# A change to a kernel

A Trainium2 kernel in raw Bass. Each change is traced through the code before it is run; then its result is given, and at the end why.

## The inputs

From the reference program:

~~~python
kernel_name = 'mk_flamingo_gated_d2_seqx_r8_cdb7c4'
~~~

The reference program's inputs, by name, type and shape:

~~~text
x: float32 [64, 128, 128]
ctx_1024: float32 [64, 120, 128]
mask_BxS2_if1: int32 [64, 120]
g_xattn: float32 [2]
g_ffn: float32 [2]
L0_xattn_ln_gamma: float32 [128]
L0_xattn_ln_beta: float32 [128]
L0_xattn_W_in: float32 [128, 1024]
L0_xattn_W_out: float32 [1024, 128]
L0_xattn_b_out: float32 [128]
L0_ffn_Wg_s: float32 [256, 128]
L0_ffn_Wu_s: float32 [256, 128]
L0_ffn_Wd_s: float32 [128, 256]
L0_ffn_Wg: float32 [8, 256, 128]
L0_ffn_Wu: float32 [8, 256, 128]
L0_ffn_Wd: float32 [8, 128, 256]
L0_ffn_Wr: float32 [8, 128]
L0_ffn_rb: float32 [8]
L1_xattn_Wq: float32 [128, 1024]
L1_xattn_bq: float32 [1024]
L1_xattn_Wk: float32 [128, 1024]
L1_xattn_bk: float32 [1024]
L1_xattn_Wv: float32 [128, 1024]
L1_xattn_bv: float32 [1024]
L1_xattn_Wo: float32 [1024, 128]
L1_xattn_bo: float32 [128]
L1_ffn_gate_w: float32 [8, 128]
L1_ffn_correction_bias: float32 [8]
L1_ffn_Wg: float32 [8, 128, 64]
L1_ffn_Wu: float32 [8, 128, 64]
L1_ffn_Wd: float32 [8, 64, 128]
L1_ffn_Wg_s: float32 [128, 64]
L1_ffn_Wu_s: float32 [128, 64]
L1_ffn_Wd_s: float32 [64, 128]
~~~

## The kernel

This version passes the check below. Parts that the changes do not touch are left out, as marked.

~~~python
from contextlib import ExitStack
import concourse.bass as bass
from concourse import mybir
F32 = mybir.dt.float32
F32R = mybir.dt.float32r
I32 = mybir.dt.int32
ALU = mybir.AluOpType
ACT = mybir.ActivationFunctionType
AX_X = mybir.AxisListType.X
B, S, D = 64, 128, 128
SC = 120
H, DH = 16, 64
# ... lines 13 to 15 left out
G = B // NB
T = NB * S
TC = NB * SC
E = 8
# ... lines 20 to 35 left out
L0B_LATE = 2
QM = 5
KT_EARLY = 5
XB = 256
REGION = B * S + XB
XN = B * S * 2 // XB + E
N_DUMP = 11
X_TRIP, X_RING = 12, 4
X_TRIPS = XN // X_TRIP
NT = XN + 5
DUMP = 100
ROWS = E * REGION + (DUMP + 2 - B * S * 2 // XB) * XB
A_JOBS = {"L0A": 2 + MT, "KT": 2 * NB, "F0": 3, "F0K": 3 + 2 * NB, "XF": 1, "X": 2 * X_TRIP, "QA": 2 + 2 * QM,
          "QB": 2 * (MT - QM), "L1": BLK + 2 * NB - D_HALVES, "R1": 1, "F1": U1}
D_JOBS = {"L0A": 2 * NB, "Q": 1, "L0B": BLK + 2 * NB, "F0": 2, "F0K": 2, "F0Y": 1, "X": 2 * X_TRIP, "XL": 1,
          "QA": QM - 2, "QB": 2 * NB - QM + 2 + EARLY, "L1": BLK - EARLY + D_HALVES, "F1": U1 + 2 * (U1 - 1) + 1}
M_JOBS = {"KT": 2, "L0B": 1, "F0": 1, "F0K": 3, "F0Y": 1, "L1": 1, "R1": 1}
LN1 = {"stat": NB, "aggr": NB, "rstd": 2}
RAISED = {
    "N": {"stat": 2 * NB, "aggr": 2 * NB, "rstd": 9, "xn0": 2 * NB, "x_in": 16, "c_in": 16},
    "L0A": {"vsq": NB, "kn2": NB, "qsq": MT, "nrm": 1, "hi": 2, "lo": 2},
    "KT": {"vs": NB, "nrm": 7, "logs": 2},
    "Q": {"scr": 16, "xb": 1},
    "L0B": LN1 | {"xn1": NB, "tanh": BLK, "zq_in": 16 * BLK // RING, "ab_in": 32 * NB},
    "F0": {"gate": 1},
# ... lines 61 to 67 stand in the diff
    "QB": {"rmax": 2 * EARLY},
    "L1": LN1 | {"xn3": NB, "rmax": 2 * (BLK - EARLY), "exp": BLK, "rsum": BLK, "pnorm": BLK},
    "R1": {"lo": 1, "gate1": 1, "route1": 20},
    "F1": {"out": 16, "added": 3 * 2 * (U1 - 1)},
}
RAISED["F0K"] = RAISED["F0"] | RAISED["KT"]
for _s in ("XF",):
    RAISED[_s] = {}
for _s in RAISED:
    RAISED[_s] = RAISED[_s] | {"a_full": A_JOBS.get(_s, 0), "a_done": A_JOBS.get(_s, 0),
                               "d_full": D_JOBS.get(_s, 0), "d_done": D_JOBS.get(_s, 0),
                               "m_full": M_JOBS.get(_s, 0), "m_done": M_JOBS.get(_s, 0)}
SECTIONS = [
    (1, [("N", 0), ("L0A", 0), ("KT", 0), ("Q", 0)]),
    (G - 1, [("N", 1), ("L0B", 0), ("L0A", 1), ("F0K", 0), ("Q", 1), ("F0Y", 0), ("W", 0)]),
    (1, [("L0B", G - 1), ("F0", G - 1), ("F0Y", G - 1), ("W", G - 1), ("RT", 0), ("XF", 0)]),
    (X_TRIPS, [("X", 0)]),
    (1, [("XL", 0), ("G", 0), ("QA", 0), ("QB", 0)]),
    (G - 1, [("G", 1), ("L1", 0), ("QA", 1), ("R1", 0), ("QB", 1), ("F1", 0)]),
    (1, [("L1", G - 1), ("R1", G - 1), ("F1", G - 1)]),
]
OPEN, ATTN0, ROUTED, EXPERTS, TURN, ATTN1, CLOSE = range(len(SECTIONS))
def raised(stages, sem):
    return sum(RAISED[s].get(sem, 0) for s, _ in stages)
for _trips, _stages in SECTIONS:
# ... lines 93 to 112 left out
    def __call__(self, sem, k=0):
        n = self.so_far(sem) + k
        each = raised(self.stages, sem)
        return self.t * each + n if self.trips > 1 and each else n
def run_stages(eng, programs):
    for section, (trips, stages) in enumerate(SECTIONS):
        if trips == 1:
            for n, (stage, d) in enumerate(stages):
                programs.get(stage, nothing)(d, At(section, n, 0))
        else:
            with eng.Fori(0, trips) as t:
                for n, (stage, d) in enumerate(stages):
                    programs.get(stage, nothing)(t + d, At(section, n, t))
# ... lines 126 to 131 left out
def kt_job(at, j):
    if at.stage() == "KT":
        return j
    return 1 + j if j < KT_EARLY else 3 + j
def g0_job(at, half):
    return (1 + KT_EARLY if at.stage() == "F0K" else 1) + half
# ... lines 138 to 157 left out
def flamingo_kernel(nc, x, ctx_in, mask, g_xattn, g_ffn, ln_gamma, ln_beta, w_in, w_out, b_out,
                    w0g, w0u, w0d, w0r, r0b, wq, bq, wk, bk, wv, bv, wo, bo,
                    w1r, c1b, w1g, w1u, w1d, w1gs, w1us, w1ds, out, scratch):
    with ExitStack() as ctx:
        def sb(name, shape, dt=F32):
            return ctx.enter_context(nc.sbuf_tensor(name, shape, dt))
        def sem(name):
            return ctx.enter_context(nc.semaphore(name))
# ... lines 166 to 193 left out
        before = sb("before", [128, E, E])
# ... lines 195 to 197 left out
        zeros = sb("zeros", [128, D])
        passed = sb("passed", [128, 4])
# ... lines 200 to 219 left out
        xn = {k: sb(f"xn_{k}", [128, NB, D]) for k in ("L0A", "F0", "L1")}
# ... lines 221 to 250 left out
        xs_in = sb("xs_in", [128, X_RING, 2, D])
        ws = sb("ws", [128, X_RING, 3, I0])
        xsT = sb("xsT", [128, 2, XB])
        ys_sb = sb("ys_sb", [128, X_RING, 2, D])
        hid_x = pT_hid[:].rearrange("p (r h t) -> p r h t", r=4, h=2)
        table = sb("table", [128, 2, NT], I32)
        ends = sb("ends", [128, E], I32)
# ... lines 258 to 295 left out
        n_blocks = sb("n_blocks", [128, E])
        blocks_before = sb("blocks_before", [128, E + 1])
        shift = sb("shift", [128, E + 1])
        expert_of = sb("expert_of", [128, NT])
        row_of = sb("row_of", [128, NT])
        cw1 = sb("cw1", [128, NB, E])
        PA = ctx.enter_context(nc.psum_tensor("PA", [128, A_BANKS, 512], F32))
        PD = ctx.enter_context(nc.psum_tensor("PD", [128, D_BANKS, 512], F32))
        PM = ctx.enter_context(nc.psum_tensor("PM", [128, 512], F32))
        w_proj = sem("w_proj")
        w_attn0 = sem("w_attn0")
        w_small = sem("w_small")
        w_ffn0 = sem("w_ffn0")
        w_attn1 = sem("w_attn1")
        w_ffn1 = sem("w_ffn1")
        const = sem("const")
        w_hi, w_lo = sem("w_hi"), sem("w_lo")
        hi_ready, lo_ready = sem("hi_ready"), sem("lo_ready")
        gated = sem("gated")
        scaled = sem("scaled")
        bvb = sem("bvb")
        bias1_full = sem("bias1_full")
        a_full, a_done = sem("a_full"), sem("a_done")
        d_full, d_done = sem("d_full"), sem("d_done")
        m_full, m_done = sem("m_full"), sem("m_done")
# ... lines 321 to 327 stand in the diff
        ys_stored = [sem(f"ys_stored{i}") for i in range(X_RING)]
        ys_last = sem("ys_last")
        g_loaded, y_loaded, comb, back_ready = sem("g_loaded"), sem("y_loaded"), sem("comb"), sem("back_ready")
        stat, aggr, rstd = sem("stat"), sem("aggr"), sem("rstd")
        xn0_ready, xn1_ready, xn2_ready, xn3_ready = sem("xn0_ready"), sem("xn1_ready"), sem("xn2_ready"), sem("xn3_ready")
        vsq_ready, kn2_ready = sem("vsq_ready"), sem("kn2_ready")
        qsq_ready = sem("qsq_ready")
        nrm, logs, scr_written = sem("nrm"), sem("logs"), sem("scr_written")
        zq_loaded = [sem(f"zq_loaded{i}") for i in range(RING)]
        ab_loaded = [sem(f"ab_loaded{i}") for i in range(2)]
        vs_ready, tanh_ready = sem("vs_ready"), sem("tanh_ready")
        xb_ready = sem("xb_ready")
        mask_ready = sem("mask_ready")
        rmax, exp_ready, rsum, pnorm = sem("rmax"), sem("exp_ready"), sem("rsum"), sem("pnorm")
        route, gate_ready, route1, gate1_ready = sem("route"), sem("gate_ready"), sem("route1"), sem("gate1_ready")
        added = sem("added")
        out_written = sem("out_written")
        x_g = x.rearrange("(g b) s d -> g s b d", b=NB)
        c_g = ctx_in.rearrange("(g b) s d -> g s b d", b=NB)
        out_g = out.rearrange("(g b) s d -> g s b d", b=NB)
        mask_g = mask.rearrange("(g b) s -> g (b s)", b=NB)
        xs = nc.dram_tensor("xs", (ROWS, D), F32, kind="Internal").ap()
        w0_all = nc.dram_tensor("w0_all", (E + 1, 128, 3, I0), F32, kind="Internal").ap()
        ys = nc.dram_tensor("ys", ((XN + 2) * XB, D), F32, kind="Internal").ap()
        x2_kept = nc.dram_tensor("x2_kept", (G, 128, NB, D), F32, kind="Internal").ap()
        pos_kept = nc.dram_tensor("pos_kept", (G, 128, 2 * NB), F32, kind="Internal").ap()
        sc_kept = nc.dram_tensor("sc_kept", (G, 128, 2, NB), F32, kind="Internal").ap()
# ... lines 355 to 372 left out
        def _(sp):
# ... lines 374 to 398 left out
            def s_q(g, at):
# ... lines 400 to 406 left out
                if at.section == OPEN:
                    for part, src in enumerate((w0g, w0u, w0d.rearrange("p u h d -> p u (h d)"))):
                        sp.dma_start(w0_all[:, :, part, :].rearrange("e p n -> p e n"), src).then_inc(w0_joined, 16)
# ... lines 410 to 417 left out
            zero_rows = zeros[:].unsqueeze(1).broadcast_to([128, 2, D])
# ... lines 419 to 438 left out
            def s_rt(g, at):
                sp.wait_ge(table_ready, at("table", 17))
                sp.wait_ge(moved, 1 + G)
                for e in range(E):
                    end = sp.value_load(ends[0:1, e:e + 1], min_val=0, max_val=ROWS - XB)
                    sp.dma_start(xs[bass.ds(end, XB), :].rearrange("(r p) d -> p r d", r=2), zero_rows).then_inc(padded, 16)
                sp.wait_ge(padded, 16 * (E + N_DUMP))
            def load_rows(entry, k):
                row = sp.value_load(table[0:1, 0, entry], min_val=0, max_val=ROWS - XB)
                sp.dma_start(xs_in[:, k % X_RING, :, :], xs[bass.ds(row, XB), :].rearrange("(r p) d -> p r d", r=2)
                             ).then_inc(xs_loaded[k % X_RING], 16)
            def store_rows(entry, k, done):
                sp.dma_start(ys_b[entry].rearrange("r p d -> p r d"), ys_sb[:, k % X_RING, :, :]).then_inc(done, 16)
            ys_b = ys.rearrange("(n r p) d -> n r p d", r=2, p=128)
            def s_xf(g, at):
                for k in range(3):
                    load_rows(slice(k + 2, k + 3), k)
            def s_x(g, at):
                for j in range(X_TRIP):
                    k = at.t * X_TRIP + j
                    sp.wait_ge(a_full, at("a_full", 2 * j - 2))
                    load_rows(bass.ds(k + 5, 1), j + 3)
                    sp.wait_ge(d_done, at("d_done", 2 * j))
                    store_rows(k, j - 2, ys_stored[(j - 2) % X_RING])
            def s_xl(g, at):
                sp.wait_ge(d_done, at("d_done", 1))
                for k in (XN - 2, XN - 1):
                    store_rows(k + 2, k, ys_last)
                sp.wait_ge(ys_last, 32)
                for k in range(X_RING):
                    sp.wait_ge(ys_stored[k], 16 + 16 * XN // X_RING)
            def s_g(g, at):
                sp.wait_ge(kept, 16 + 48 * G)
                if at.section == ATTN1:
                    sp.wait_ge(comb, at("comb"))
                    sp.wait_ge(mask_ready, at("mask"))
                    sp.wait_ge(a_done, at("a_done"))
                sp.dma_start(posg[:], pos_kept[g]).then_inc(g_loaded, 16)
                sp.dma_start(scg[:], sc_kept[g]).then_inc(g_loaded, 16)
                sp.dma_start(xg[:], x2_kept[g]).then_inc(g_loaded, 16)
                sp.dma_start(c_raw[:], c_g[g]).then_inc(craw_loaded, 16)
                sp.dma_start(mask_in[:], mask_g[g].rearrange("(a n) -> a n", a=1).broadcast_to([128, TC])).then_inc(mask_loaded, 16)
            def s_f1(g, at):
                sp.wait_ge(d_done, at("d_done", D_JOBS["F1"]))
                sp.dma_start(out_g[g], x3[:]).then_inc(out_written, 16)
            run_stages(sp, {"N": s_n, "L0A": s_l0a, "Q": s_q, "L0B": s_l0b, "W": s_w, "RT": s_rt, "XF": s_xf, "X": s_x,
                            "XL": s_xl, "G": s_g, "F1": s_f1})
            sp.wait_ge(out_written, 16 * G + 16)
            sp.wait_ge(scr_written, 16 * G)
        @block.gpsimd
        def _(pool):
            for tile, value in ((ident, 0.0), (causal, 0.0), (head_of, 0.0), (before, 1.0), (before4, 1.0),
                                (eps4, LN_EPS), (minus_half, -0.5), (w1d_sb, 0.0), (n2, 1.0)):
                pool.memset(tile[:], value).then_inc(const, 1)
            pool.memset(x3[:], 0.0).then_inc(out_written, 16)
            pool.wait_ge(const, 9)
            pool.affine_select(out=ident[:], in_=ident[:], compare_op=ALU.not_equal, fill=1.0, base=0,
                               pattern=[[-1, 128]], channel_multiplier=1).then_inc(const, 1)
            pool.affine_select(out=causal[:], in_=causal[:], compare_op=ALU.is_ge, fill=MASKED, base=0,
                               pattern=[[-1, SC]], channel_multiplier=1).then_inc(const, 1)
            pool.wait_ge(const, 11)
            by_head = head_of[:].rearrange("p g c -> p (g c)")
            pool.memset(by_head[0:64, 0::32 + 2], 1.0).then_inc(const, 1)
            pool.wait_ge(const, 12)
            pool.memset(by_head[64:128, 1::32 + 2], 1.0).then_inc(const, 1)
            pool.wait_ge(const, 13)
            pool.affine_select(out=before[:], in_=before[:], compare_op=ALU.is_ge, fill=0.0, base=-1,
                               pattern=[[1, E], [-1, E]], channel_multiplier=0).then_inc(const, 1)
            pool.affine_select(out=before4[:], in_=before4[:], compare_op=ALU.is_ge, fill=0.0, base=-1,
                               pattern=[[1, E // 2], [-1, E // 2]], channel_multiplier=0).then_inc(const, 1)
            pool.memset(earlier[:], 1.0).then_inc(const, 1)
            pool.memset(ones[:], 1.0).then_inc(const, 1)
            pool.memset(zeros[:], 0.0).then_inc(const, 1)
            pool.memset(below[:], 1.0).then_inc(const, 1)
            for e in range(E + 1):
                pool.memset(first_row[:, e:e + 1], float(e * REGION)).then_inc(const, 1)
            pool.memset(ys_sb[:], 0.0).then_inc(const, 1)
            pool.memset(ws[:, X_RING - 1, 2, :], 0.0).then_inc(const, 1)
# ... lines 517 to 524 stand in the diff
            pool.affine_select(out=below[:], in_=below[:], compare_op=ALU.is_ge, fill=0.0, base=-1,
                               pattern=[[1, E + 1], [-1, E]], channel_multiplier=0).then_inc(const, 1)
            pool.iota(expert_no[:], pattern=[[1, E + 1]], base=0, channel_multiplier=0,
                      allow_small_or_imprecise_dtypes=True).then_inc(const, 1)
            pool.iota(ramp[:], pattern=[[XB, B * S // XB]], base=0, channel_multiplier=0,
                      allow_small_or_imprecise_dtypes=True).then_inc(const, 1)
            pool.iota(block_no[:], pattern=[[1, NT]], base=-2, channel_multiplier=0,
                      allow_small_or_imprecise_dtypes=True).then_inc(const, 1)
            pool.wait_ge(const, N_CONST - 2)
            for k in range(2):
                pool.memset(block_no[:, k:k + 1], float(DUMP + k)).then_inc(const, 1)
            def rstd_of(at, k, n, src, dst, parts=128):
                pool.tensor_tensor(rst[0:parts, dst, :], src, eps4[0:parts, :], ALU.add).then_inc(rstd, 1)
                pool.wait_ge(rstd, at("rstd", k + 1))
                pool.tensor_tensor(rst[0:parts, dst, :], rst[0:parts, dst, :], minus_half[0:parts, :], ALU.pow).then_inc(rstd, 1)
            def p_n(g, at):
                if at.section == OPEN:
                    input_norms(at)
            def input_norms(at):
                pool.wait_ge(aggr, at("aggr", NB))
                rstd_of(at, 0, 2, mv[:, 0:NB, 1], 0)
                pool.wait_ge(rstd, at("rstd", 2))
                pool.tensor_tensor(rst[:, 1, :], rst[:, 0, :], rst[:, 0, :], ALU.mult).then_inc(rstd, 1)
                pool.wait_ge(rstd, at("rstd", 3))
                pool.tensor_tensor(rst[:, 1, :], rst[:, 1, :], mv[:, 0:NB, 1], ALU.mult).then_inc(rstd, 1)
# ... lines 550 to 558 left out
            def p_l0a(g, at):
# ... lines 560 to 562 left out
            def scale_values(at):
                pool.wait_ge(nrm, at("nrm", 7))
                for b in range(NB):
                    pool.wait_ge(a_full, at("a_full", kt_job(at, 2 * b + 1) + 1))
                    val = v_sb[:, b, :].rearrange("p (h d) -> p h d", h=H)
                    pool.tensor_tensor(val, val, rkh[:, b * H:(b + 1) * H].unsqueeze(2).broadcast_to([SC, H, DH]),
                                       ALU.mult).then_inc(vs_ready, 1)
            def p_kt(g, at):
                scale_values(at)
            def p_q(g, at):
                if at.section == ATTN0:
                    pool.wait_ge(d_done, at.coming("F0Y")("d_done", 1))
                pool.wait_ge(scaled, 2)
                pool.wait_ge(x_loaded, at("x_in"))
                pool.tensor_tensor(x1[:], x_in[:], bias0_sb[:].unsqueeze(1).broadcast_to([128, NB, D]), ALU.add).then_inc(xb_ready, 1)
            def p_l0b(g, at):
                if at.section == ATTN0:
                    input_norms(at.before())
                p_ln(at, 5)
            def p_w(g, at):
                pool.wait_ge(place, at("place"))
                pool.tensor_tensor(passed[:, 0:1], zeros[:, 0:1], zeros[:, 0:1], ALU.add)
                for k in range(2):
                    for b in range(NB):
                        pool.indirect_dma_start(xs, bass.IndirectOffsetOnAxis(pos[:, k * NB + b:k * NB + b + 1], 0),
# ... lines 588 to 608 stand in the diff
                pool.tensor_tensor(passed[:, 1:2], zeros[:, 0:1], zeros[:, 0:1], ALU.add)
                for k in range(2):
                    for b in range(NB):
                        pool.indirect_dma_start(yg[:, k, b, :], None, ys,
                                                bass.IndirectOffsetOnAxis(pos_y[:, k * NB + b:k * NB + b + 1], 0)).then_inc(y_loaded, 16)
            def combine(at):
                pool.wait_ge(y_loaded, at("y_in", 16 * 2 * NB))
                pool.wait_ge(g_loaded, at("g_in", 48))
                if at.section == ATTN1:
                    pool.wait_ge(xn2_ready, at("xn2"))
                for k in range(2):
                    pool.tensor_tensor(yg[:, k, :, :], yg[:, k, :, :], scg[:, k, :].unsqueeze(2).broadcast_to([128, NB, D]),
                                       ALU.mult).then_inc(comb, 1)
                pool.wait_ge(comb, at("comb", 1))
                pool.tensor_tensor(xc[:], xg[:], yg[:, 0, :, :], ALU.add).then_inc(comb, 1)
                pool.wait_ge(comb, at("comb", 3))
                pool.tensor_tensor(xc[:], xc[:], yg[:, 1, :, :], ALU.add).then_inc(comb, 1)
            def p_g(g, at):
                if at.section == TURN:
                    pool.wait_ge(ys_last, 32)
                    for k in range(X_RING):
                        pool.wait_ge(ys_stored[k], 16 + 16 * XN // X_RING)
                if at.section == TURN:
                    gather(at)
                    combine(at)
                    p_ln(at, 7)
            def p_qa(g, at):
                pool.wait_ge(scaled, 7)
                pool.wait_ge(m_done, at("m_done"))
                pool.wait_ge(comb, at("comb"))
                pool.tensor_tensor(x2[:], xc[:], bias1_sb[:].unsqueeze(1).broadcast_to([128, NB, D]), ALU.add).then_inc(xb_ready, 1)
            def p_l1(g, at):
                for n in range(BLK):
                    blk = er[:, n % RING, 0:HB * SC].rearrange("p (h k) -> p h k", h=HB)
                    pool.wait_ge(rsum, at("rsum", n + 1))
                    pool.tensor_tensor(blk, blk, rrc[:, n % RING, :].unsqueeze(2).broadcast_to([128, HB, SC]),
                                       ALU.mult).then_inc(pnorm, 1)
                    if n == 1 and at.section == ATTN1:
                        gather(at.before())
                    if n == 6 and at.section == ATTN1:
                        combine(at.before())
                    if n == 13 and at.section == ATTN1:
                        p_ln(at.before(), 7)
# ... lines 652 to 658 stand in the diff
            act.wait_ge(w_small, N_SMALL)
            nc.scalar.activation(gates[:], gates_in[:], ACT.Tanh).then_inc(gated, 1)
            act.wait_ge(w_proj, 16 * (4 + 2 * 2))
            for hi, lo, whole in PARTS:
                nc.scalar.activation(hi, whole, ACT.Copy).then_inc(w_hi, 1)
            def bank(at, k):
                act.wait_ge(a_full, at("a_full", k + 1))
                return PA[:, at.bank("a_done", A_BANKS, k), :]
            def inputs(at, k, **norm):
                width, hi, whole = ((T, xT[:], x_all), (TC, cT.rearrange("p b k -> p (b k)"), c_all))[k]
                src = bank(at, k)[:, 0:width]
                func = ACT.Identity if norm else ACT.Copy
                nc.scalar.activation(hi, src, func, **norm).then_inc(hi_ready, 1)
                nc.scalar.activation(whole, src, func, **norm).then_inc(a_done, 1)
            def a_l0a(g, at):
                if at.after("L0B"):
                    act.wait_ge(d_done, at.before()("d_done", s_job(BLK - RING + 1) + 1))
                for k in range(2):
                    inputs(at, k, bias=beta_sb[:, 0:1], scale=gamma_sb[:, 0:1])
                def square(b):
                    act.wait_ge(d_done, at("d_done", 2 * b + 2))
                    if b >= 1:
                        act.wait_ge(kn2_ready, at("kn2", b))
                    nc.scalar.activation(vsq[:], v_sb[:, b, :], ACT.Square).then_inc(vsq_ready, 1)
# ... lines 683 to 733 left out
                            row = er[:, n % RING, i * SC:(i + 1) * SC]
                            last = nc.scalar.activation(row, row, ACT.Exp, bias=nmx[:, n % RING, i:i + 1], scale=DH ** -0.5,
                                                        accum_out=rsm[:, n % RING, i:i + 1])
                        last.then_inc(exp_ready, 1)
                    if T_LAG <= s < BLK + T_LAG:
                        n = s - T_LAG
                        nc.scalar.activation(pT[:, n % P_RING, :, :], bank(at, t_job(n))[0:SC, :].rearrange(
                            "p (h q) -> p h q", h=HB), ACT.Copy).then_inc(a_done, 1)
                    if s >= AV_LAG + 2 * D_HALVES and (s - AV_LAG) % 2 == 0:
                        k = (s - AV_LAG) // 2
                        nc.scalar.activation(oT[:, k % 2, :, :], bank(at, ot_job(k)).rearrange("p (m q) -> p m q", m=NB),
                                             ACT.Copy).then_inc(a_done, 1)
            def a_f0(g, at):
                with_kt = at.stage() == "F0K"
                nc.scalar.activation(xTf, bank(at, 0), ACT.Copy).then_inc(a_done, 1)
                if with_kt:
                    for j in range(KT_EARLY - 1):
                        keys(at, kt_job(at, j), j)
                    log_norms(at)
                    keys(at, kt_job(at, KT_EARLY - 1), KT_EARLY - 1)
                for half in range(2):
                    nc.scalar.activation(sg[:, half, :], bank(at, g0_job(at, half)), ACT.Silu).then_inc(a_done, 1)
                act.wait_ge(m_done, at("m_done", M_JOBS[at.stage()]))
                nc.scalar.activation(gth[:], lgt[:], ACT.Tanh, scale=0.5).then_inc(gate_ready, 1)
# ... lines 758 to 767 stand in the diff
            def a_r1(g, at):
                nc.scalar.activation(cx_hi, bank(at, 0), ACT.Copy)
                nc.scalar.activation(xTf1, bank(at, 0), ACT.Copy).then_inc(a_done, 1)
            def a_f1(g, at):
                if at.after("R1"):
                    gate1(at.before())
                for j in range(U1):
                    if j >= 2:
                        act.wait_ge(d_done, at("d_done", u1_job(j - 2) + 1))
                    parts = 64 if j == 0 else 128
                    nc.scalar.activation(sg[0:parts, j % 2, :], bank(at, j)[0:parts, :], ACT.Silu).then_inc(a_done, 1)
            run_stages(act, {"L0A": a_l0a, "KT": a_kt, "F0K": a_f0, "L0B": a_l0b, "F0": a_f0, "XF": a_xf, "X": a_x, "QA": a_qa,
                             "QB": a_qb, "L1": a_l1, "R1": a_r1, "F1": a_f1})
        @block.vector
        def _(dve):
            for k, (hi, lo, whole) in enumerate(PARTS):
                dve.wait_ge(w_hi, k + 1)
                nc.vector.tensor_tensor(lo, whole, hi.bitcast(F32), ALU.subtract).then_inc(w_lo, 1)
            dve.wait_ge(const, N_CONST)
            dve.wait_ge(gated, 1)
            dve.wait_ge(w_attn0, 16)
            nc.vector.tensor_scalar(wout_sb[:], wout_sb[:], gates[:, 0:1], 0.5, ALU.mult, ALU.mult).then_inc(scaled, 1)
            nc.vector.tensor_scalar(bias0_sb[:], bias0_sb[:], gates[:, 0:1], None, ALU.mult).then_inc(scaled, 1)
            nc.vector.tensor_scalar(bias1_sb[:], bias1_sb[:], gates[:, 1:2], None, ALU.mult).then_inc(scaled, 1)
# ... lines 792 to 794 left out
            def scale_rest():
# ... lines 796 to 803 left out
                nc.vector.tensor_tensor(bias1_sb[:], PM[:, 0:D], bias1_sb[:], ALU.add).then_inc(scaled, 1)
            def bank(at, k):
                dve.wait_ge(d_full, at("d_full", k + 1))
# ... lines 807 to 818 left out
            def input_norms(at, step):
# ... lines 820 to 825 left out
                if step == 2:
                    dve.wait_ge(rstd, at("rstd", 7))
                    normalise(x_in, xn["L0A"], 0, 3, 128, xn0_ready)
# ... lines 829 to 841 left out
            def v_l0a(g, at):
                if at.section == OPEN:
                    lower_parts(at)
                def key_norms(b):
                    dve.wait_ge(vsq_ready, at("vsq", b + 1))
                    nc.vector.tensor_reduce(nw[0:SC, 1, b * H:(b + 1) * H],
                                            vsq[:].rearrange("p (h d) -> p h d", h=H), AX_X, ALU.add).then_inc(kn2_ready, 1)
                for j in range(2 * NB):
# ... lines 850 to 853 left out
                    if j == 1 and at.after("L0B"):
                        dve.wait_ge(moved, at("moved", 1))
# ... lines 856 to 868 left out
            def norm_roots(at):
# ... lines 870 to 876 left out
                nc.vector.scalar_tensor_tensor(qrow[:, 1, :], nw2[:, 0, :], 1.5, rn0[:, 0, :], ALU.add, ALU.mult).then_inc(nrm, 1)
                nc.vector.scalar_tensor_tensor(rkh[:], nw2[0:SC, 1, :], 1.5, rn0[0:SC, 1, :], ALU.add, ALU.mult).then_inc(nrm, 1)
                nc.vector.tensor_scalar(zk[:], lg2[0:SC, 1, :], 0.25, -HALF_LOG_COS_EPS, ALU.mult, ALU.add).then_inc(nrm, 1)
# ... lines 880 to 883 left out
            def residual(at, src, dst):
                dve.wait_ge(xb_ready, at("xb"))
                dve.wait_ge(m_full, at("m_full", 1))
                nc.vector.tensor_tensor(dst[:], PM[:].rearrange("p (b d) -> p b d", b=NB), src[:], ALU.add).then_inc(m_done, 1)
# ... lines 888 to 891 left out
            def v_l0b(g, at):
                dve.wait_ge(scaled, 3)
                for s in range(BLK + 4):
                    if s < BLK:
                        dve.wait_ge(tanh_ready, at("tanh", s + 1))
                        nc.vector.scalar_tensor_tensor(pT[:, s % P_RING, :, :].rearrange("p h q -> p (h q)"),
                                                       er[0:SC, s % RING, :], 1.0, bank(at, s_job(s))[0:SC, :],
                                                       ALU.add, ALU.mult).then_inc(d_done, 1)
# ... lines 900 to 906 left out
                if at.section == ATTN0:
                    lower_parts(at.coming("L0A"))
                residual(at, x1, x1)
                row_stats(at, 0, x1, 2 * NB, 128)
            def v_qa(g, at):
# ... lines 912 to 916 left out
                nc.vector.tensor_tensor(maskb, maskb, causal[:].unsqueeze(1).broadcast_to([128, NB, SC]),
                                        ALU.add).then_inc(mask_ready, 1)
# ... lines 919 to 934 left out
            def masked_scores(at, n):
# ... lines 936 to 939 left out
                nc.vector.tensor_tensor(blk, bank(at, s1_job(n))[:, 0:HB * SC].rearrange("p (h k) -> p h k", h=HB),
                                        maskb[:, n * HB // H, :].unsqueeze(1).broadcast_to([128, HB, SC]),
                                        ALU.add).then_inc(d_done, 1)
# ... lines 943 to 970 left out
            def places(at):
                dve.wait_ge(table_ready, 17)
# ... lines 973 to 979 left out
                nc.vector.tensor_reduce(back[:], above[:], AX_X, ALU.add).then_inc(back_ready, 1)
# ... lines 981 to 990 left out
            def ranks(done, name, at, k, scores, tri, n, beats, ties):
# ... lines 992 to 1001 left out
                nc.vector.tensor_reduce(rank[:, :, 0:n], beats, AX_X, ALU.add).then_inc(done, 1)
# ... lines 1003 to 1006 left out
            def router0(at):
                dve.wait_ge(gate_ready, at("gate"))
                nc.vector.tensor_scalar(prob[:], gth[:], 0.5, 0.5, ALU.mult, ALU.add).then_inc(route, 1)
# ... lines 1010 to 1012 left out
            def router1(at):
                dve.wait_ge(gate1_ready, at("gate1", 1))
                nc.vector.tensor_scalar(prob1[:], gth1[:], 0.5, 0.5, ALU.mult, ALU.add).then_inc(route1, 1)
                dve.wait_ge(route1, at("route1", 1))
                nc.vector.tensor_tensor(biased[:], prob1[:], c1b_sb[:].unsqueeze(1).broadcast_to([128, NB, E]),
                                        ALU.add).then_inc(route1, 1)
                dve.wait_ge(route1, at("route1", 2))
                nc.vector.tensor_tensor(gsum[:], pairs[:, :, :, 0], pairs[:, :, :, 1], ALU.add).then_inc(route1, 1)
# ... lines 1021 to 1028 left out
            def router1_experts(at):
# ... lines 1030 to 1032 left out
                nc.vector.tensor_reduce(wsum[:], wsel[:], AX_X, ALU.add).then_inc(route1, 1)
                dve.wait_ge(route1, at("route1", 17))
                nc.vector.tensor_scalar(wrec[:], wsum[:], 1e-20, 1 / ROUTE_SCALE, ALU.add, ALU.mult).then_inc(route1, 1)
# ... lines 1036 to 1041 left out
            def v_f0(g, at):
                with_kt = at.stage() == "F0K"
                if at.after("L0B"):
                    dve.wait_ge(moved, at("moved", 1))
# ... lines 1046 to 1049 left out
                nc.vector.tensor_tensor(lgt[:], PM[:, 0:NB * E].rearrange("p (b e) -> p b e", b=NB),
                                        r0b_sb[:].unsqueeze(1).broadcast_to([128, NB, E]), ALU.add).then_inc(m_done, 1)
# ... lines 1052 to 1058 left out
            def v_f0y(g, at):
                router0(at)
                dve.wait_ge(kept, at("kept", 16))
                nc.vector.tensor_tensor(x2[:], bank(at, 0).rearrange("p (b d) -> p b d", b=NB), x1[:], ALU.add).then_inc(d_done, 1)
                dve.wait_ge(m_full, at("m_full", 1))
                nc.vector.tensor_tensor(spot[:], PM[:, 0:NB * E].rearrange("p (b e) -> p b e", b=NB),
                                        start_row[:].unsqueeze(1).broadcast_to([128, NB, E]), ALU.add).then_inc(place, 1)
                dve.wait_ge(place, at("place", 1))
                nc.vector.tensor_tensor(start_row[:], start_row[:], PM[:, NB * E:NB * E + E], ALU.add).then_inc(m_done, 1)
# ... lines 1068 to 1073 left out
                nc.vector.tensor_reduce(picked[:].rearrange("p k b -> p (k b)"), pick[:].rearrange("p k b e -> p (k b) e"),
                                        AX_X, ALU.add).then_inc(place, 1)
# ... lines 1076 to 1080 left out
            def v_rt(g, at):
                n = at("table")
                nc.vector.tensor_tensor(count[:], start_row[:], first_row[:, 0:E], ALU.subtract).then_inc(table_ready, 1)
                dve.wait_ge(table_ready, n + 1)
                full = room[:, 0:E * (B * S // XB)].rearrange("p (e n) -> p e n", e=E)
                nc.vector.tensor_tensor(full, count[:].unsqueeze(2).broadcast_to([128, E, B * S // XB]),
                                        ramp[:].unsqueeze(1).broadcast_to([128, E, B * S // XB]), ALU.is_gt).then_inc(table_ready, 1)
                dve.wait_ge(table_ready, n + 2)
                nc.vector.tensor_reduce(n_blocks[:], full, AX_X, ALU.add).then_inc(table_ready, 1)
                dve.wait_ge(table_ready, n + 3)
                lower = room[:, 512:512 + (E + 1) * E].rearrange("p (i j) -> p i j", i=E + 1)
                nc.vector.tensor_tensor(lower, below[:], n_blocks[:].unsqueeze(1).broadcast_to([128, E + 1, E]), ALU.mult).then_inc(table_ready, 1)
                dve.wait_ge(table_ready, n + 4)
                nc.vector.tensor_reduce(blocks_before[:], lower, AX_X, ALU.add).then_inc(table_ready, 1)
                dve.wait_ge(table_ready, n + 5)
                nc.vector.scalar_tensor_tensor(shift[:], blocks_before[:], float(-XB), first_row[:], ALU.mult, ALU.add).then_inc(table_ready, 1)
                past = room[:, 0:NT * E].rearrange("p (n e) -> p n e", n=NT)
                nc.vector.tensor_tensor(past, block_no[:].unsqueeze(2).broadcast_to([128, NT, E]),
                                        blocks_before[:, 1:E + 1].unsqueeze(1).broadcast_to([128, NT, E]), ALU.is_ge).then_inc(table_ready, 1)
                dve.wait_ge(table_ready, n + 7)
                nc.vector.tensor_reduce(expert_of[:], past, AX_X, ALU.add).then_inc(table_ready, 1)
                dve.wait_ge(table_ready, n + 8)
                mine = room[:, 1024:1024 + NT * (E + 1)].rearrange("p (n e) -> p n e", n=NT)
                nc.vector.tensor_tensor(mine, expert_of[:].unsqueeze(2).broadcast_to([128, NT, E + 1]),
                                        expert_no[:].unsqueeze(1).broadcast_to([128, NT, E + 1]), ALU.is_equal).then_inc(table_ready, 1)
                dve.wait_ge(table_ready, n + 9)
                nc.vector.tensor_tensor(mine, mine, shift[:].unsqueeze(1).broadcast_to([128, NT, E + 1]), ALU.mult).then_inc(table_ready, 1)
                dve.wait_ge(table_ready, n + 10)
                nc.vector.tensor_reduce(row_of[:], mine, AX_X, ALU.add).then_inc(table_ready, 1)
                dve.wait_ge(table_ready, n + 11)
                nc.vector.scalar_tensor_tensor(row_of[:], block_no[:], float(XB), row_of[:], ALU.mult, ALU.add).then_inc(table_ready, 1)
                dve.wait_ge(table_ready, n + 12)
                nc.vector.tensor_copy(table[:, 0, :], row_of[:]).then_inc(table_ready, 1)
                nc.vector.tensor_copy(table[:, 1, :], expert_of[:]).then_inc(table_ready, 1)
                nc.vector.tensor_copy(ends[:], start_row[:]).then_inc(table_ready, 1)
                nc.vector.tensor_tensor(step_of[:, 1:E], shift[:, 1:E], shift[:, 0:E - 1], ALU.subtract).then_inc(table_ready, 1)
                nc.vector.tensor_scalar(step_of[:, 0:1], shift[:, 0:1], float(-2 * XB), None, ALU.add).then_inc(table_ready, 1)
                scale_rest()
            def v_x(g, at):
                for j in range(X_TRIP):
# ... lines 1121 to 1123 left out
                    k = (j - 1) % X_RING
                    dve.wait_ge(ys_stored[k], at("ys_out", 16 + 16 * ((j - 1) // X_RING + (k >= 2))))
                    nc.vector.tensor_copy(ys_sb[:, k, :, :], bank(at, 2 * j + 1)[:, 0:2 * D].rearrange("p (r d) -> p r d", r=2)).then_inc(d_done, 1)
            def v_xl(g, at):
                k = (XN - 1) % X_RING
                dve.wait_ge(ys_stored[k], at("ys_out", 16))
# ... lines 1130 to 1135 left out
            def v_f1(g, at):
                for u in range(U1 + 1):
# ... lines 1138 to 1142 left out
                    if u == 1:
# ... lines 1144 to 1148 left out
                        nc.vector.tensor_tensor(x3[:], y, x3[:], ALU.add).then_inc(d_done, 1)
                    if u >= 2:
                        for part in range(2):
                            dve.wait_ge(d_done, at("d_done", y1_job(u - 2, part if u > 2 else 0) + 1))
                            y = bank(at, y1_job(u - 1, part)).rearrange("p (b e d) -> p b e d", b=2, e=2)
                            for r in range(2):
                                e = 2 * (u - 2) + r
                                for b in range(2):
                                    tile = x3[:, 2 * part + b, :]
                                    step = nc.vector.scalar_tensor_tensor(tile, y[:, b, r, :], cw1[:, 2 * part + b, e:e + 1],
                                                                          tile, ALU.mult, ALU.add)
# ... lines 1160 to 1164 left out
            run_stages(dve, {"N": v_n, "L0A": v_l0a, "KT": v_kt, "Q": v_q, "L0B": v_l0b, "F0": v_f0, "F0K": v_f0, "F0Y": v_f0y,
                             "RT": v_rt, "X": v_x, "XL": v_xl, "G": v_g, "QA": v_qa, "QB": v_qb, "L1": v_l1, "R1": v_r1, "F1": v_f1})
        @block.tensor
        def _(pe):
# ... lines 1169 to 1207 left out
            def values(at, job, weights, j):
                b, half = j // 2, j % 2
                cols = slice(half * 512, half * 512 + 512)
                product(d_bank(at, job)[0:SC, :], (cT[:, b, :], cT_lo[:, b, :]),
                        (weights[0][:, cols], weights[1][:, cols])).then_inc(d_full, 1)
            def t_l0a(g, at):
# ... lines 1214 to 1217 left out
                turn_tiles(at, 0, xn["L0A"], 128, S)
                pe.wait_ge(xn0_ready, at("xn0"))
                turn_tiles(at, 1, c_in, SC, SC)
                if at.after("L0B"):
                    finish_l0b(at.before())
                for m in range(MT):
                    rows = slice(m * 128, (m + 1) * 128)
# ... lines 1225 to 1247 left out
            def t_q(g, at):
                pe.wait_ge(nrm, at("nrm", -2))
                pe.transpose(d_bank(at, 0)[:, 0:128], qrow[:].rearrange("p a b -> p (a b)"), ident[:]).then_inc(d_full, 1)
# ... lines 1251 to 1274 left out
            def key_scores(k, even, odd):
                b = k // 2
                for i in range(HB):
                    t = HB * (k % 2) + i
                    cols = slice(i * S, (i + 1) * S)
                    up = pe.matmul(even[0:SC, cols], kT[0:64, b, t, :], qT[0:64, t, b * S:(b + 1) * S], start=True, stop=True)
                    low = pe.matmul(odd[0:SC, cols], kT[64:128, b, t, :], qT[64:128, t, b * S:(b + 1) * S], start=True, stop=True)
                up.then_inc(d_full, 1)
                low.then_inc(d_full, 1)
            def query_scores(k, even, odd):
                b = k // 2
                for i in range(HB):
                    t = HB * (k % 2) + i
                    cols = slice(i * SC, (i + 1) * SC)
                    up = pe.matmul(even[:, cols], qT[0:64, t, b * S:(b + 1) * S], kT[0:64, b, t, :], start=True, stop=True)
                    low = pe.matmul(odd[:, cols], qT[64:128, t, b * S:(b + 1) * S], kT[64:128, b, t, :], start=True, stop=True)
                up.then_inc(d_full, 1)
                low.then_inc(d_full, 1)
            def t_l0b(g, at):
                pe.wait_ge(scaled, 3)
                for s in range(BLK + 4):
# ... lines 1296 to 1305 left out
                    if s >= 3 and s % 2 == 1 and (s - 3) // 2 < 2 * NB:
# ... lines 1307 to 1309 left out
                        attention_out(dst, k).then_inc(d_full, 1)
# ... lines 1311 to 1332 left out
            def project_in(at, tiles):
                for m in tiles:
                    rows = slice(m * 128, (m + 1) * 128)
# ... lines 1336 to 1352 left out
            def t_l1(g, at):
                for s in range(EARLY, BLK + AV_LAG + 2):
# ... lines 1355 to 1374 left out
                    if s >= AV_LAG and s % 2 == 0 and (s - AV_LAG) // 2 < 2 * NB:
                        k = (s - AV_LAG) // 2
                        if k < D_HALVES:
                            dst = d_bank(at, ov_job(k))
                            pe.wait_ge(a_done, at("a_done", t_job(2 * k + 1) + 1))
                            attention_out(dst, k).then_inc(d_full, 1)
# ... lines 1381 to 1389 left out
            def t_f0(g, at):
                pe.wait_ge(scaled, 4)
                pe.wait_ge(xn1_ready, at("xn1"))
                with_kt = at.stage() == "F0K"
# ... lines 1394 to 1405 left out
                for half in range(2):
                    cols = slice(half * 128, half * 128 + 128)
                    pe.matmul(a_bank(at, g0_job(at, half)), w0g_sb[:, cols], xTf, start=True, stop=True).then_inc(a_full, 1)
                    pe.matmul(d_bank(at, half), w0u_sb[:, cols], xTf, start=True, stop=True).then_inc(d_full, 1)
# ... lines 1410 to 1412 left out
            def t_f0y(g, at):
# ... lines 1414 to 1419 left out
                last.then_inc(d_full, 1)
# ... lines 1421 to 1431 left out
            def turn_rows(at, job, k):
                dst = a_bank(at, job)
                for r in range(2):
                    last = pe.transpose(dst[:, r * 128:(r + 1) * 128], xs_in[:, k % X_RING, r, :], ident[:])
                last.then_inc(a_full, 1)
            def expert_out(at, job, k):
                dst = d_bank(at, job, job - (2 if at.stage() == "X" else 1))
                for r in range(2):
                    for half in range(2):
                        last = pe.matmul(dst[:, r * D:(r + 1) * D], hid_x[:, k % 4, half, r * 128:(r + 1) * 128],
                                         ws[:, k % X_RING, 2, half * D:(half + 1) * D], start=(half == 0), stop=(half == 1))
                last.then_inc(d_full, 1)
# ... lines 1444 to 1446 left out
            def t_x(g, at):
                for j in range(X_TRIP):
                    pe.wait_ge(ws_loaded[j % X_RING], at("ws_in", 16 * (j // X_RING + 1)))
                    gate, up = a_bank(at, 2 * j, 2 * j), d_bank(at, 2 * j)
                    for part, dst, full in ((0, gate, a_full), (1, up, d_full)):
                        for half in range(2):
                            last = pe.matmul(dst[:, half * XB:(half + 1) * XB], ws[:, j % X_RING, part, half * 128:half * 128 + 128],
                                             xsT[:, j % 2, :], start=True, stop=True)
                        last.then_inc(full, 1)
                    pe.wait_ge(xs_loaded[(j + 1) % X_RING], at("xs_in", 16 * ((j + 1) // X_RING + 1)))
                    turn_rows(at, 2 * j + 1, j + 1)
                    expert_out(at, 2 * j + 1, j - 1)
            def t_xl(g, at):
                expert_out(at, 0, XN - 1)
# ... lines 1461 to 1466 left out
            def t_f1(g, at):
                for u in range(U1 + 1):
                    if u < U1:
# ... lines 1470 to 1474 left out
                        product(d_bank(at, u1_job(u))[0:rows, :], (w1u_hi[:, w, 0:rows], w1u_lo[:, w, 0:rows]),
                                (cx_hi, cx_lo)).then_inc(d_full, 1)
                    if u == 1:
# ... lines 1478 to 1481 left out
                        last.then_inc(d_full, 1)
                    if u >= 2:
                        for part in range(2):
# ... lines 1485 to 1489 left out
                            last.then_inc(d_full, 1)
            run_stages(pe, {"L0A": t_l0a, "KT": t_kt, "F0K": t_f0, "Q": t_q, "L0B": t_l0b, "F0": t_f0, "F0Y": t_f0y, "RT": t_rt, "XF": t_xf,
                            "X": t_x, "XL": t_xl, "QA": t_qa, "QB": t_qb, "L1": t_l1, "R1": t_r1, "F1": t_f1})
def kernel(**inputs):
# ... lines 1494 to 1524 left out
    scratch = nc.dram_tensor("scratch", (G, 128, 128), F32, kind="Internal").ap()
# ... lines 1526 to 1528 left out
~~~

## The check

Each version is built for the chip and then run in the instruction-level simulator with its race detector on. The run must end, and the outputs must be finite and agree with the reference within bounds. A version can fail by a data race, a semaphore race, a deadlock, NaN or inf, wrong values, a read of memory that it has not written, or a refusal by the build. The simulator fills memory that was never written with NaN and refuses most reads of bytes that still belong to an earlier tile. The race detector takes semaphore waits and drains, with what follows from them, as order. Queue order serves between TensorE's matmuls and transposes, except in the row-tile case below; on another engine it does not order a compute instruction's write after an earlier compute instruction's read, whatever the distance. It also counts as data races, when nothing orders them, two engines on one PSUM bank and 32-partition quadrant, reads included; two matmuls from different row tiles of one tiling mode into one bank and quadrant; and two Pool instructions in which different Q7 cores both read or both write the same 16 partitions, the cores being counted from each operand's start partition. A wait on an engine's compute instruction covers its earlier compute instructions. Most reads of SBUF or PSUM bytes last written under another tensor's name are refused, padding included.

## Change 1, to the kernel above

~~~diff
--- before.py
+++ after.py
@@ -61,7 +61,7 @@
     "F0Y": {"route": 7, "place": 9},
     "W": {"moved": 1, "kept": 48, "sent": 16 * 2 * NB},
     "RT": {"table": 17},
-    "X": {"asked": X_TRIP, "xs_in": 16 * X_TRIP // X_RING, "ws_in": 16 * X_TRIP // X_RING, "ys_out": 16 * X_TRIP // X_RING},
+    "X": {"xs_in": 16 * X_TRIP // X_RING, "ws_in": 16 * X_TRIP // X_RING, "ys_out": 16 * X_TRIP // X_RING},
     "XL": {"ys_all": 32},
     "G": LN1 | {"back": 4, "g_in": 48, "y_in": 16 * 2 * NB, "comb": 4, "xn2": NB, "craw_in": 16, "mask_in": 16},
     "QA": {"hi": 2, "lo": 2, "mask": 2, "xb": 1},
@@ -321,7 +321,6 @@
         x_loaded, c_loaded = sem("x_loaded"), sem("c_loaded")
         craw_loaded, mask_loaded = sem("craw_loaded"), sem("mask_loaded")
         place, kept, sent, moved, w0_joined = sem("place"), sem("kept"), sem("sent"), sem("moved"), sem("w0_joined")
-        asked = sem("asked")
         table_ready, padded = sem("table_ready"), sem("padded")
         xs_loaded = [sem(f"xs_loaded{i}") for i in range(X_RING)]
         ws_loaded = [sem(f"ws_loaded{i}") for i in range(X_RING)]
@@ -517,8 +516,7 @@
             for k in range(X_RING):
                 pool.memset(posg[:, k:k + 1], 0.0).then_inc(ys_stored[k], 16)
             pool.memset(scg[:], 0.0).then_inc(kept, 16)
-            pool.memset(passed[:, 0:3], 0.0).then_inc(moved, 1)
-            pool.memset(passed[:, 3:4], 0.0).then_inc(asked, 1)
+            pool.memset(passed[:], 0.0).then_inc(moved, 1)
             pool.wait_ge(const, 30)
             pool.affine_select(out=earlier[:], in_=earlier[:], compare_op=ALU.is_ge, fill=0.0, base=-1,
                                pattern=[[1, 128]], channel_multiplier=-1).then_inc(const, 1)
@@ -588,21 +586,6 @@
                                                 xn["F0"][:, b, :], None).then_inc(sent, 16)
                 pool.wait_ge(sent, at("sent", 16 * 2 * NB))
                 pool.tensor_tensor(passed[:, 2:3], zeros[:, 0:1], zeros[:, 0:1], ALU.add).then_inc(moved, 1)
-            def load_expert(entry, k):
-                e = pool.value_load(table[0:1, 1, entry], min_val=0, max_val=E)
-                pool.dma_start(ws[:, k % X_RING, :, :], w0_all[bass.ds(e, 1), :, :, :].rearrange("e p w n -> (e p) w n")
-                               ).then_inc(ws_loaded[k % X_RING], 16)
-            def p_xf(g, at):
-                pool.wait_ge(table_ready, at("table"))
-                pool.wait_ge(w0_joined, 48)
-                for k in range(2):
-                    load_expert(slice(k + 2, k + 3), k)
-            def p_x(g, at):
-                for j in range(X_TRIP):
-                    pool.wait_ge(d_full, at("d_full", 2 * j))
-                    pool.wait_ge(asked, at("asked", j + 1))
-                    pool.tensor_tensor(passed[:, 3:4], zeros[:, 0:1], zeros[:, 0:1], ALU.add).then_inc(asked, 1)
-                    load_expert(bass.ds(at.t * X_TRIP + j + 4, 1), j + 2)
             def gather(at):
                 pool.wait_ge(comb, at("comb"))
                 pool.wait_ge(back_ready, at("back", 4))
@@ -652,7 +635,7 @@
                 p_ln(at, 6)
             def p_f0(g, at):
                 scale_values(at)
-            run_stages(pool, {"N": p_n, "L0A": p_l0a, "KT": p_kt, "F0K": p_f0, "Q": p_q, "L0B": p_l0b, "W": p_w, "XF": p_xf, "X": p_x, "G": p_g,
+            run_stages(pool, {"N": p_n, "L0A": p_l0a, "KT": p_kt, "F0K": p_f0, "Q": p_q, "L0B": p_l0b, "W": p_w, "G": p_g,
                               "QA": p_qa, "L1": p_l1})
         @block.scalar
         def _(act):
@@ -758,10 +741,20 @@
                 if with_kt:
                     for j in range(KT_EARLY, 2 * NB):
                         keys(at, kt_job(at, j), j)
+            def load_expert(entry, k):
+                e = act.value_load(table[0:1, 1, entry], min_val=0, max_val=E)
+                act.dma_start(ws[:, k % X_RING, :, :], w0_all[bass.ds(e, 1), :, :, :].rearrange("e p w n -> (e p) w n")
+                              ).then_inc(ws_loaded[k % X_RING], 16)
             def a_xf(g, at):
+                act.wait_ge(table_ready, at("table"))
+                act.wait_ge(w0_joined, 48)
+                for k in range(2):
+                    load_expert(slice(k + 2, k + 3), k)
                 nc.scalar.activation(xsT[:, 0, :], bank(at, 0)[:, 0:XB], ACT.Copy).then_inc(a_done, 1)
             def a_x(g, at):
                 for j in range(X_TRIP):
+                    act.wait_ge(d_full, at("d_full", 2 * j))
+                    load_expert(bass.ds(at.t * X_TRIP + j + 4, 1), j + 2)
                     act.wait_ge(d_done, at("d_done", 2 * (j - 2) + 1))
                     nc.scalar.activation(sg[:, j % 2, :], bank(at, 2 * j), ACT.Silu).then_inc(a_done, 1)
                     nc.scalar.activation(xsT[:, (j + 1) % 2, :], bank(at, 2 * j + 1)[:, 0:XB], ACT.Copy).then_inc(a_done, 1)
~~~

### Trace

1. Diff by hunk.
 - `RAISED["X"]` loses `"asked": X_TRIP`; `xs_in`, `ws_in` and `ys_out` keep their values.
 - The semaphore `asked` is removed.
 - Two memsets over `passed[:, 0:3]` and `passed[:, 3:4]` become one over `passed[:]` that raises `moved` by 1.
 - Pool's `load_expert`, `p_xf` and `p_x` go, with their waits on `table_ready`, `w0_joined`, `d_full` and `asked`.
 - Pool's stage table drops "XF" and "X".
 - ACT gains `load_expert`. `a_xf` gains two waits and two loads into `ws` slots 0 and 1. `a_x` gains a `d_full` wait and one load per trip, into slot `(j + 2) % 4`.

2. Bookkeeping. Does any count still expect `asked`? Every printed use is in a removed line. `moved` gets one start increment as before, so `sp.wait_ge(moved, 1 + G)` keeps its meaning. `const` is raised by neither the old nor the new `passed` memset, so `N_CONST` and `wait_ge(const, 30)` are unaffected. Column 3 of `passed` has no reader in the printed lines; columns 0 to 2 keep the same writers on the same engine. `passed` is [128, 4], so the wider memset stays in bounds.

3. Legality of the new ACT instructions. The transfer is fp32 to fp32, with no cast, accumulate or transpose. The Trainium skill's DMA page allows a plain DMA issued from ACT as HWDGE, with SP as the other such engine. Destination `ws[:, k, :, :]` is 128 partitions of 3*I0 contiguous elements, and the source row of `w0_all` is [128, 3, I0]. The leading count of 128 gives all 16 engines, with a handful of descriptors each, far under 65,535. Completion adds 16, as the waits count. SP already uses `value_load` with a `bass.ds(k + 5, 1)` entry and a dynamic DRAM offset in the same loop, so the addressing form is one an HWDGE issuer uses here. Register allocation on ACT is not printed; nothing shown suggests a shortage.

4. Who writes `table` before ACT reads it? `at("table")` at XF is the RT total, 17. The increments in `v_rt` are: count 1, full 2, n_blocks 3, lower 4, blocks_before 5, shift 6, past 7, expert_of 8, mine 9 and 10, row_of 11 and 12, three copies 13 to 15, step_of 16 and 17. The wait therefore covers `table[:, 1, :]`. No later printed line rewrites it. Highest entry: t = 5, j = 11 gives 60 + 11 + 4 = 75. XN = 64 + 8 = 72 and NT = 77, so the index is in bounds.

5. Who writes `w0_all`? Three SP DMAs in `s_q` at OPEN, each +16 on `w0_joined`, 48 in all. ACT waits for 48 before its first load, and later loads follow that wait in ACT's sequencer. Index max is E = 8 in a tensor of E + 1 rows. Closed.

6. `ws` slot 3, part 2 is zeroed by a Pool memset. Formerly Pool issued the overwriting DMA; does ACT's have an order after that memset? The first load into slot 3 is at t = 0, j = 1. ACT has waited on `table_ready` 17, raised by DVE after `dve.wait_ge(const, N_CONST)`. Pool's memset raises `const`, so memset, DVE, ACT is a chain of waits. It also precedes PE's read: at j = 0 `expert_out(at, 1, -1)` reads `ws[:, 3, 2]`, and the slot 3 load at j = 1 waits for `d_full` base + 2, which is that very job 1. Closed both ways.

7. Overwrite hazard on the ring. D jobs per trip j are 2j (up projection of block j) and 2j + 1 (`expert_out` of block j - 1). The load at j replaces block j - 2 in slot `(j + 2) % 4`.
 - t = 0, j = 0: slot 2 has no earlier load; the wait is the base alone.
 - j = 2: slot 0 held block 0. The wait of base + 4 covers jobs 0 to 3, and job 3 is `expert_out` of block 0, its last reader. Gate and up reads of block 0 are earlier PE instructions, which that wait also covers.
 - j = 6: base + 12 covers job 11, `expert_out` of block 4, slot 0. Right slot.
 - t = 1, j = 0: `at` adds 24 per loop trip. Job 23 of the previous trip is `expert_out` of block 10, slot 2, the slot being loaded.
 - t = 5, j = 11: block 73 goes to slot 1; job 21 reads block 69, slot 1. XL reads slot 71 % 4 = 3, last filled at t = 5, j = 9, and left alone after that.

8. Could `ws_loaded` be met by another DMA's increments? Per slot, three loads per X trip give 48, and `at("ws_in", 16 * (j // 4 + 1))` counts them. Slots 0 and 1 run one ahead through XF. The next load on slot 0, at j = 2, starts only after job 3, which PE issues after its wait for 16 on that slot at j = 0. Slot 2: the load at j = 4 waits for base + 8, after PE's j = 2 wait. One load per slot is in flight, as the skill's DMA page asks. The final loads of blocks 72 and 73 are never awaited; `ws` has no printed reader afterwards and is its own tensor.

9. Deadlock: ACT now waits for `d_full` before its own Silu. At trip j it needs job 2j - 1, `expert_out` of block j - 2 in PE trip j - 1. Before that job PE needs `xsT` for block j - 1, copied in ACT trip j - 2; the weights of block j - 1, issued in ACT trip j - 3 (XF for early ones); bank releases from earlier A and D jobs; and `hid` of block j - 2, from Silu in ACT trip j - 2. None is ACT trip j. At j = 2: job 3 needs Silu of block 0 and `ws` slot 1 from XF. Weights of block 2 were issued at j = 0, before PE trip 2 wants them. At t = 1, j = 0, PE must finish trip 11 of the previous loop turn, whose inputs come from ACT trips up to 10. SP's `load_rows(j + 3)` depends on `a_full` of 2j - 2 jobs and not on ACT's new lines. In XF the two loads sit ahead of the first `xsT` copy but wait only on RT and OPEN work. No cycle; the exact bank and hid waits in PE and DVE lie in unprinted lines, unchanged.

10. Did Pool rely on the removed waits for phase TURN? `p_g` waits for `ys_last` 32, all `ys_stored` at 16 + 16*18 = 304, and `gather` waits for `back_ready` at 4, raised by DVE in G, after `v_xl`. That orders Pool after the X stages of DVE and PE. `combine` waits for `g_loaded` at 48, and SP issues those loads after `kept` 16 + 48*G, which covers the stored `x2`. `p_qa` also waits for `scaled` 7, past all of RT. The extra Pool waits carried nothing these do not.

11. Weighing. No certain or possible fault was found. The riskiest new access is ACT's DMA into a `ws` slot still read by PE, closed by `act.wait_ge(d_full, at("d_full", 2 * j))`; next is the new in-line wait on ACT, shown free of a cycle. Residual doubt lies in unprinted bank arithmetic and ACT registers. The forecast is a pass.

Verdict before the run: it passes the check (chance of passing: 90 in 100).

### Result

The version failed with a semaphore race.

~~~text
SemaphoreRace: The program ends on core 0 but no engine of the core is ordered after these semaphore increments. Wait for each on core 0 before the program ends (a plain Pool drain also waits for Pool's own DMAs):
  semaphore $136 ws_loaded0: Activation (I-2354) (incremented it to 304)
  semaphore $137 ws_loaded1: Activation (I-2388) (incremented it to 304)
~~~

## Trying a fix

Step 8 names the loads: ACT's unawaited blocks 72 and 73 raise `ws_loaded0` and `ws_loaded1` to 16 + 18 * 16 = 304, instructions I-2354 and I-2388. Slots 2 and 3 end at 288, which PE awaits. An engine must await both 304s; ACT's end stalls no stage.

~~~diff
--- before.py
+++ after.py
@@ -772,4 +772,6 @@
             run_stages(act, {"L0A": a_l0a, "KT": a_kt, "F0K": a_f0, "L0B": a_l0b, "F0": a_f0, "XF": a_xf, "X": a_x, "QA": a_qa,
                              "QB": a_qb, "L1": a_l1, "R1": a_r1, "F1": a_f1})
+            for k in range(2):
+                act.wait_ge(ws_loaded[k], 16 + 16 * XN // X_RING)
         @block.vector
         def _(dve):
~~~

Slots 0 and 1 each get one load in XF and three in each of six X trips, so 16 + 16 * 72 // 4 = 304 is reached exactly and counts every increment. The waits follow all of ACT's work, and the awaited transfers are already issued, so no cycle can form. No other stage count moves. The remaining risk is a fault that the check would report only after this one; the data hazards traced through `d_full` look closed. Chance of passing: 93 in 100.

The patched version passed the check.

The run confirms that the two waits order ACT after its last loads; the patched version was not run on a chip. The patch cures the fault: ACT cannot finish before both transfers land, and the loads stay on ACT. It gives up no overlap between stages, since the waits follow all of ACT's stages. SP's closing waits, beside `out_written`, are another place for them.

## Why change 1 failed

The rule comes from the message: before the program ends, some engine of the core must be ordered after every DMA's semaphore increment, whether or not anything reads the data.

The passing kernel issued the same surplus loads from Pool. The message says that a plain Pool drain also waits for Pool's own DMAs, so a drain at the end likely covered them; ACT's loads have no such cover.

On a chip the bytes land in `ws`, which no later printed line reads, and fifteen ATTN1 trips follow, so harm is unlikely; not run.

The trace in hindsight. Step 8 held the fact and dismissed it: "The final loads of blocks 72 and 73 are never awaited; `ws` has no printed reader afterwards and is its own tensor." It treated an unawaited DMA as a question of data only and assumed that an increment needs no waiter.

The printed code hints otherwise. The end of the SP program waits on `out_written` and `scr_written` after all its work is issued, and `s_xl` waits for `ys_last` and for every `ys_stored[k]` at its full count, though there `gather` reads `ys` later and so needs the order for its data too.

Step 10 asked what Pool lost only up to TURN: "The extra Pool waits carried nothing these do not." That concerned waits and missed what issuing from Pool itself gave, likely the cover of a Pool drain at the end. Step 11's "No certain or possible fault was found" rested on the dismissal in step 8 and was false. The block, slot and job numbers in steps 7 and 8 recount correctly.

To carry over. When DMAs move from Pool to another issuing engine, compare each semaphore's final value with the largest value any engine awaits, and look at prefetches past the last block, even where their data is never read. Where the two values differ, ask whether a drain or another wait still orders an engine of the core after the last increments; it is a fault only if none does.
